# A change to a kernel

A Trainium2 kernel in Tile. Each change is traced through the code before it is run; then its result is given, and at the end why.

## The inputs

From the reference program:

~~~python
kernel_name = 'mk_gnn_preln_d1_gnn_r8_ca77dd'
_drawn_inputs = setup_inputs
def setup_inputs(seed: int=0):
    np.random.seed(seed)
    _w = jnp.asarray
    def _rec_inputs():
        import jax
        import jax.numpy as jnp
        _gk = jax.random.key(seed)
        x = -0.000202 + 1 * jax.random.normal(jax.random.fold_in(_gk, 1), (6250, 128), jnp.float32)
        src = jax.random.randint(jax.random.fold_in(_gk, 2), (200000,), 0, 6250, jnp.int32)
        dst = jnp.minimum((6250 * jax.random.uniform(jax.random.fold_in(_gk, 3), (200000,)) ** 2.0).astype(jnp.int32), 49999)
        _o = jnp.argsort(dst, stable=True)
        src = src[_o]
        dst = dst[_o]
        edge_attr_20 = jax.random.uniform(jax.random.fold_in(_gk, 11), (200000, 20), jnp.float32, 0.0, 1)
        edge_weight1 = jax.random.uniform(jax.random.fold_in(_gk, 13), (200000, 1), jnp.float32, 0.0, 1)
        return (x, src, dst, edge_attr_20, edge_weight1)
    x, src, dst, edge_attr_20, edge_weight1 = _rec_inputs()
    def _L0_gnn_setup():
        import jax, jax.numpy as jnp
        import numpy as np
        N_ATOMS = 6250
        N_PAIRS = 200000
        F = 128
        NF = 128
        RBF = 20
        LOG2 = float(np.log(2.0))
        def shifted_softplus(x):
            return jax.nn.softplus(x) - LOG2
        key = jax.random.key(seed)
        ks = jax.random.split(key, 12)
        inv = lambda n: 1.0 / np.sqrt(n)
        return {'atomic_embedding': jax.random.normal(ks[0], (N_ATOMS, F), jnp.float32), 'pair_indices': jax.random.randint(ks[1], (2, N_PAIRS), 0, N_ATOMS, jnp.int32), 'f_ij': jax.random.uniform(ks[2], (N_PAIRS, RBF), jnp.float32), 'f_ij_cutoff': jax.random.uniform(ks[3], (N_PAIRS, 1), jnp.float32), 'W_in': jax.random.normal(ks[4], (F, NF), jnp.float32) * inv(F), 'W_f1': jax.random.normal(ks[5], (RBF, NF), jnp.float32) * inv(RBF), 'b_f1': jnp.zeros((NF,), jnp.float32), 'W_f2': jax.random.normal(ks[6], (NF, NF), jnp.float32) * inv(NF), 'b_f2': jnp.zeros((NF,), jnp.float32), 'W_o1': jax.random.normal(ks[7], (NF, F), jnp.float32) * inv(NF), 'b_o1': jnp.zeros((F,), jnp.float32), 'W_o2': jax.random.normal(ks[8], (F, F), jnp.float32) * inv(F), 'b_o2': jnp.zeros((F,), jnp.float32)}
    _L0_gnn_all = _L0_gnn_setup()
    _L0_gnn_in = {k: v for k, v in _L0_gnn_all.items() if k in ('W_in', 'W_f1', 'b_f1', 'W_f2', 'b_f2', 'W_o1', 'b_o1', 'W_o2', 'b_o2')}
    del _L0_gnn_all
    return {'x': x, 'src': src, 'dst': dst, 'edge_attr_20': edge_attr_20, 'edge_weight1': edge_weight1, 'L0_gnn_W_in': _L0_gnn_in['W_in'], 'L0_gnn_W_f1': _L0_gnn_in['W_f1'], 'L0_gnn_b_f1': _L0_gnn_in['b_f1'], 'L0_gnn_W_f2': _L0_gnn_in['W_f2'], 'L0_gnn_b_f2': _L0_gnn_in['b_f2'], 'L0_gnn_W_o1': _L0_gnn_in['W_o1'], 'L0_gnn_b_o1': _L0_gnn_in['b_o1'], 'L0_gnn_W_o2': _L0_gnn_in['W_o2'], 'L0_gnn_b_o2': _L0_gnn_in['b_o2']}
def setup_inputs(seed=0):
    import zlib
    import numpy as np
    out = dict(_drawn_inputs(seed))
    spreads = {'L0_gnn_b_f1': (0.0, 0.1),
     'L0_gnn_b_f2': (0.0, 0.1),
     'L0_gnn_b_o1': (0.0, 0.1),
     'L0_gnn_b_o2': (0.0, 0.1)}
    factors = {}
    for name, (base, spread) in spreads.items():
        noise = np.random.default_rng([zlib.crc32(name.encode()), seed]).standard_normal(out[name].shape)
        drawn = base * np.exp(spread * noise) if base else spread * noise
        out[name] = jnp.asarray(drawn.astype(out[name].dtype))
    for name, factor in factors.items():
        out[name] = (out[name] * factor).astype(out[name].dtype)
    return out
~~~

## The kernel

This version passes the check below. Parts that the changes do not touch are left out, as marked.

~~~python
from contextlib import ExitStack
import concourse.bass as bass
import concourse.tile as tile
from concourse import mybir
from concourse._compat import with_exitstack
F32 = mybir.dt.float32
BF16 = mybir.dt.bfloat16
I32 = mybir.dt.int32
I16 = mybir.dt.int16
F16 = mybir.dt.float16
AF = mybir.ActivationFunctionType
ALU = mybir.AluOpType
AX = mybir.AxisListType
PSUM = bass.MemoryType.PSUM
DRAM = bass.MemoryType.DRAM
SP = mybir.EngineType.SP
EPS = 1e-5
P = 128
SC = 1024
SEG = 512
GRP = 16
CAP = 32
BCAP = 16
# ... lines 24 to 34 stand in the diff
    "pm": (1, "D2"), "rem1": (2, "DM"), "rem2": (2, "DR"), "ext": (2, "AX"), "p0": (3, "PE2"), "p1": (3, "PE2"),
    "p2": (4, "PE1"), "p3": (4, "PE1"), "o0": (4, "A0"), "o1": (4, "A0"), "o2": (5, "L"), "o3": (5, "A0"), "rg0": (4, "A1"), "rg1": (5, "A1"),
    "over_pe": (1, "PE1"), "over_out": (1, "PE1"), "over_idx": (5, "DM"), "over_dg": (6, "L"), "over_row": (6, "PE2"),
    "over_eq": (1, "D0"), "over_sum": (8, "PE2"), "over_copy": (1, "A0"), "over_ji": (2, "DM"), "over_int": (3, "AX"),
    "so0": (-4, "D2"), "so1": (-2, "D2"), "so2": (-1, "DR"), "evac": (1, "DM"), "unit": (0, "PE2"), "rk_group": (-6, "DR"),
    "rk_local": (-2, "D2"), "rk_count": (-5, "PE2"), "rk_own": (-4, "D0"), "rk_over": (-2, "PE2"), "rk_slot": (-1, "D1"),
    "stat": (-1, "DR"), "rs0": (0, "AX"), "norm": (0, "D2"), "tp": (1, "PE2"), "relu": (2, "AE"), "mm": (2, "PE1"),
    "x1": (3, "L"), "rm": (3, "D0"), "x2": (3, "A2"), "x3": (4, "DR"), "fmax": (3, "D2"), "f1": (0, "A1"),
    "f2": (0, "D2"), "f3": (1, "A2"), "f4": (1, "D2"), "l_eq": (1, "DM"), "l_count": (2, "PE2"), "l_dup": (1, "D0"),
    "l_scan": (1, "D1"), "l_before": (1, "PE2"), "l_index": (1, "D0"), "l_id": (2, "DR"), "l_place": (4, "PE2"),
    "l_take": (1, "D0"), "l_dg": (0, "AE"), "l_same": (1, "D0"), "l_sum": (1, "PE2"), "l_copy": (1, "L"),
    "l_ji": (1, "DM"), "l_int": (4, "L"),
}
UCLASS = 0
LSHIFT = 0
MAGIC = 12582912.0
BIG = 1024
SW = 16
LEARLY = 12
LLAG = 12
LASTLAG = 5
LCAP = 7
LZERO = (9, 11, 13, 41)
PW = 387
MW = 388
PREP_GAP = 15
TAIL_AHEAD = 6
WIN = 21
WSEG = 256
HB = 64
NR = 3 * WIN
NACC = 4
FPARTS = ((0, 3), (3, 2), (5, 1))
CQ = 16
EARLY_N = 256
ZMAX = 59.5
HALF_AT = 64
@with_exitstack
def tile_gnn(ctx: ExitStack, tc: tile.TileContext, x, fB, cT, srcT, srcr, srci, dstr, win_, wf1, wf2, bias, bo1c, wo1,
             wo2, consts, ident, cmap, out, n_edges):
    nc = tc.nc
    N = out.shape[0]
    NP = x.shape[0]
    NB, RB, BE = fB.shape
    EP = NB * BE
    KF = 6 * RB
    K1 = KF + 3
    FE = RB * BE // P
    NSC = EP // SC
    HALF = NSC // 2
    spread = big(NSC)
    NCH = -(-n_edges // P)
    NQ = -(-NCH // 4)
    NPT = NP // P
    groups = node_groups(NP)
    tgroups = [(g * 512, min(4, (NP - g * 512) // P)) for g in range(-(-NP // 512))]
    NG = len(groups)
    caps = base_caps(NP, NSC)
    ACC_R = NP + P
    GN = NP // GRP
    ZR = 10 if ACC_R % 10 == 0 else 1
    ZEARLY = 3
    K1_END, K2_END, K3_END = 0, 16, 100
    Z2, Z3 = range(ZR), range(14, 14 + 3 * ZR, 3)
    mpq = sorted_quads(NQ)
    mpi = {q: n for n, q in enumerate(mpq)}
    rounds = unit_rounds(mpq)
    uslots = unit_slots(rounds)
    units = {i for us in uslots for i in us}
    mbufs = [max(len(qs) + sum(q > qs[-1] and q + 4 <= us[2 * j + 1] for q in mpq) for qs, us in zip(rounds, uslots))
             for j in range(2)]
    splain = [q for q in range(NQ) if q not in mpi]
    plain = {q: n for n, q in enumerate(splain)}
    NS = len(splain)
    SR = -(-NS // 2)
    LB, LE = listed(NS) if spread else (0, 0)
    CE = min(128, EP // P) if spread else EP // P
    CB = min(4 * NS + 64, EP // P) if spread else 0
    lend = splain[LE - 1] if LE else 0
    scat = [0] * (NQ + 60)
# ... lines 115 to 133 left out
    wk = edge.enter_context(tc.tile_pool(name="wk", bufs=2))
    sp_ = edge.enter_context(tc.tile_pool(name="sp", bufs=4))
    ps = edge.enter_context(tc.tile_pool(name="ps", bufs=2, space=PSUM))
# ... lines 137 to 165 left out
    iotw = cp.tile([P, GN // 2 + SLOTS], F16, name="iot")
    iot = iotw[:, GN // 2:]
# ... lines 168 to 246 left out
        hps = ps.tile([P, 4, P], F32, tag="B", name="hps", bufs=4)
# ... lines 248 to 257 left out
        xps = ps.tile([P, 4, P], F32, tag="B", name="xps", bufs=4)
# ... lines 259 to 388 left out
        t = ps.tile([P, 512], F32, tag="B", name="lcnt", bufs=4)
# ... lines 390 to 394 left out
    def l_dup(w, g):
        if g == 0:
            lst["dup", w] = sp_.tile([P, 4 * SW], F32, tag="ldup", name="ldup", bufs=2)
        gg = (LB + SW * w) // 4 + g
        nc.vector.tensor_scalar(lst["dup", w][:, 16 * g:16 * g + 16], lst.pop(("cnt", gg))[:, :16], wgt2, None,
                                op0=ALU.is_ge)
    def l_scan(w):
        n = 4 * wsize[w]
        dup = lst["dup", w][:, :n]
        j = sp_.tile([P, 4 * SW], F32, tag="lj", name="lj", bufs=1)[:, :n]
        nc.vector.tensor_tensor_scan(j, dup, dup, 0.0, op0=ALU.add, op1=ALU.max)
        jd = sp_.tile([P, 4 * SW], BF16, tag="ljd", name="ljd", bufs=1)[:, :n]
        nc.vector.tensor_tensor(jd, j, dup, op=ALU.mult)
        tot = sp_.tile([P, 1], BF16, tag="ltot", name="ltot", bufs=1)
        nc.vector.tensor_copy(tot, j[:, n - 1:])
        lst["j", w], lst["jd", w], lst["tot", w] = j, jd, tot
    def l_before(w):
        t = ps.tile([P, 512], F32, tag="B", name="lpre", bufs=4)
        nc.tensor.matmul(t[:, 0:1], tri, lst.pop(("tot", w)), start=True, stop=True)
        lst["pre", w] = t
    def l_index(w):
        n0 = 4 * (LB + SW * w)
        n = 4 * wsize[w]
        dup, j, pre = lst.pop(("dup", w))[:, :n], lst.pop(("j", w)), lst.pop(("pre", w))[:, 0:1]
        row = sp_.tile([P, 4 * SW], F32, tag="lrow", name="lrow", bufs=1)[:, :n]
        nc.vector.tensor_scalar(row, j, pre, None, op0=ALU.add)
        oh = sp_.tile([P, P + LCAP + 1], BF16, tag="loh", name="loh", bufs=1)
        nc.vector.tensor_scalar(oh[:, :P + LCAP], iotl, pre, None, op0=ALU.is_equal)
        bad = sp_.tile([P, 4 * SW], F32, tag="lbad", name="lbad", bufs=1)[:, :n]
        nc.vector.tensor_scalar(bad, row, float(P), None, op0=ALU.is_gt)
        nc.vector.scalar_tensor_tensor(bad, j, float(LCAP), bad, op0=ALU.is_gt, op1=ALU.max)
        nc.vector.tensor_scalar(row, row, float(l_base(w) - 1), None, op0=ALU.add)
        nc.vector.scalar_tensor_tensor(j, row, trash, bad, op0=ALU.subtract, op1=ALU.mult)
        nc.vector.tensor_tensor(row, row, j, op=ALU.subtract)
        nc.vector.tensor_tensor(row, row, dup, op=ALU.mult)
        ji = sp_.tile([P, 4 * SW], I32, tag="lji", name="lji", bufs=2)[:, :n]
        nc.vector.tensor_tensor(ji, row, srcT_sb[:, n0:n0 + n], op=ALU.max)
        nc.vector.tensor_tensor(dropT[:, n0:n0 + n], bad, dup, op=ALU.mult)
        lst["ji", w], lst["oh", w] = ji, oh
    def l_id(w):
        n0 = 4 * (LB + SW * w)
        jd = lst.pop(("jd", w))
        own = sp_.tile([P, LCAP], F32, tag="lown", name="lown", bufs=1)
        n = 4 * wsize[w]
        t = wk.tile([P, 4 * SW], BF16, tag="lsel", name="lsel", bufs=1)[:, :n]
        for k in range(LCAP):
            nc.vector.scalar_tensor_tensor(t, jd, float(k + 1), srcT_sb[:, n0:n0 + n], op0=ALU.is_equal,
                                           op1=ALU.mult, accum_out=own[:, k:k + 1])
        two = sp_.tile([P, LCAP, 2], BF16, tag="ltwo", name="ltwo", bufs=1)
        nc.vector.tensor_copy(two[:, :, 0], own)
        nc.vector.tensor_tensor(two[:, :, 1], own, two[:, :, 0], op=ALU.subtract)
        lst["two", w] = two
    def l_place(w):
        t = ps.tile([P, 512], F32, tag="B", name="lid", bufs=4)
        oh, two = lst.pop(("oh", w)), lst.pop(("two", w))
        for k in range(LCAP):
            o = LCAP - 1 - k
            nc.tensor.matmul(t[:, 0:2], oh[:, o:o + P], two[:, k], start=(k == 0), stop=(k == LCAP - 1))
        lst["lid", w] = t
    def l_take(w):
        nc.vector.tensor_reduce(idl[:, w:w + 1], lst.pop(("lid", w))[:, 0:2], axis=AX.X, op=ALU.add)
    def l_load(j):
        t_ = wk.tile([P, NACC, P], F32, tag="lm", name="lm", bufs=2)
        lst["m", j] = t_
        for k in range(NACC):
            o = l_base(j)
            nc.sync.dma_start(t_[:, k], accs[k][o:o + P, :])
    def l_start(j):
        mp["L", j] = {"so": idl[:, j:j + 1]}
    def l_dg(j):
        dg = wk.tile([P, P], F32, tag="ldg", name="ldg", bufs=1)
        nc.scalar.mul(dg, idt, idl[:, j:j + 1])
        mp["L", j]["dg"] = dg
    def l_same(j):
        eq = wk.tile([P, P], F32, tag="leq", name="leq", bufs=1)
        nc.vector.tensor_scalar(eq, mp["L", j].pop("row")[:, :P], idl[:, j:j + 1], None, op0=ALU.is_equal)
        mp["L", j]["eq"] = eq
    def l_sum(j):
        t = ps.tile([P, 512], F32, tag="B", name="lsum", bufs=4)
        for k in range(NACC):
            nc.tensor.matmul(t[:, :P], mp["L", j]["eq"], lst["m", j][:, k], start=(k == 0), stop=(k == NACC - 1))
        nc.tensor.matmul(t[:, P:P + 1], mp["L", j]["eq"], wgt, start=True, stop=True)
        mp["L", j]["sum"] = t
    def l_copy(j):
        s = sp_.tile([P, 132], F32, tag="os", name="os", bufs=6)
        nc.scalar.copy(s[:, :P + 1], mp["L", j].pop("sum")[:, :P + 1])
        mp["L", j]["os"] = s
    def l_ji(j):
        jd = sp_.tile([P, 2], F32, tag="ojd", name="ojd", bufs=5)
        nc.vector.tensor_scalar(jd[:, 0:1], idl[:, j:j + 1], trash, None, op0=ALU.subtract)
        nc.vector.scalar_tensor_tensor(jd[:, 1:2], mp["L", j]["os"][:, P:P + 1], wgt2, jd[:, 0:1], op0=ALU.is_lt,
                                       op1=ALU.mult)
        mp["L", j]["jd"] = jd
    def nchunks(q):
        return min(4, NCH - 4 * q)
    def s2_pe_x(q):
        wn = loads[q // 2][2]
        j = q % 2
        xg = ps.tile([P, 4, P], F32, tag="A", name="xg", bufs=4)
        W = ps.tile([P, 4, P], F32, tag="A", name="W", bufs=4)
        a, b = j * HB, (1 - j) * HB
        nc.tensor.matmul(W.rearrange("p c f -> p (c f)"), onesb[b:b + HB],
                         b2rep[b:b + HB].rearrange("k c f -> k (c f)"), start=True, stop=False)
        for c in range(4):
            nc.tensor.matmul(xg[:, c, :], st[q]["oh"][a:a + NR, c * P:(c + 1) * P], wn[a:a + NR, c * P // seg_of(q // 2), :],
                             start=True, stop=True)
        st[q]["xg"] = xg
        st[q]["W"] = W
    def s2_pe_w(q):
        W = st[q]["W"]
        for c in range(4):
            nc.tensor.matmul(W[:, c, :], st[q]["a"][:, c * P:(c + 1) * P], w2, start=False, stop=(c == 3))
    def s2_copy(q):
        xc = wk.tile([P, 4, P], F32, tag="xc", name="xc")
        for c in range(4):
            nc.scalar.mul(xc[:, c, :], st[q]["xg"][:, c, :], late["c", q // CQ][:, 4 * (q % CQ) + c:4 * (q % CQ) + c + 1])
        st[q]["xc"] = xc
    def s2_m(q):
        if q in mpi:
            m = part_new(q)
        elif plainq(q):
            m = ms[plain[q] % 2]
        else:
            m = sp_.tile([P, 4, 132], F32, tag="s", name="s", bufs=6)
        nc.vector.tensor_tensor(m[:, :, :P], st[q]["W"], st[q]["xc"], op=ALU.mult)
        st[q]["m"] = m
    def s3_pe(q):
        if not plainq(q):
            return
        m = st[q]["m"]
        st[q]["p"] = []
        for h in range(2):
            pp = ps.tile([P, 2, 256], F32, tag="B", name="pp", bufs=4)
            for c in range(2):
                k = 2 * h + c
                nc.tensor.matmul(pp[:, c, :129], st[q]["eq"][:, k, :], m[:, k, :129], start=True, stop=True)
            st[q]["p"].append(pp)
    def s3_copy(q, h):
        if not plainq(q):
            return
        if h == 0:
            st[q]["s"] = sp_.tile([P, 4, 132], F32, tag="s", name="s", bufs=6)
        nc.scalar.copy(st[q]["s"][:, 2 * h:2 * h + 2, :129], st[q]["p"][h][:, :, :129])
    def s3_idx(q):
        if not plainq(q):
            return
        s = st[q]["s"]
        jf = sp_.tile([P, 4], F32, tag="jf", name="jf")
        g = plain[q] // 4
        if late.get("jg") != g:
            late["jg"] = g
            late["jd"] = sp_.tile([P, 16], F32, tag="jd", name="jd", bufs=2)
            n16 = min(16, 4 * NS - 16 * g)
            nc.vector.tensor_scalar(late["jd"][:, :n16], srcT_sb[:, 16 * g:16 * g + n16], trash, None,
                                    op0=ALU.subtract)
        k = 4 * (plain[q] % 4)
        jd = late["jd"][:, k:k + 4]
        nc.vector.scalar_tensor_tensor(jf, s[:, :, 128], wgt2, jd, op0=ALU.is_lt, op1=ALU.mult)
        st[q]["jf"] = jf
    def s3_ji(q):
        if not plainq(q):
            return
        ji = sp_.tile([P, 4], I32, tag="ji", name="ji", bufs=6)
        nc.scalar.activation(ji, st[q]["jf"], AF.Identity, bias=trash)
        st[q]["ji"] = ji
    def acc_of(k):
        if k < K1_END:
            return 0
# ... lines 563 to 577 left out
    def rank_group(r):
        qs = mpq[RKQ * r:RKQ * r + RKQ]
        nc4 = 4 * len(qs)
        srcf = wk.tile([P, 4 * RKQ], F32, tag="srcf", name="srcf", bufs=1)
        o = 4 * (NS + RKQ * r)
        nc.vector.tensor_scalar(srcf[:, :nc4], srcT_sb[:, o:o + nc4], float(GN // 2), None, op0=ALU.subtract)
        srcf = srcf[:, :nc4]
        cnt = wk.tile([P, 4 * RKQ], F32, tag="cnt", name="cnt", bufs=1)[:, :nc4]
        nc.vector.tensor_scalar(cnt, srcf, 1.0 / GN, 0.5 / GN, op0=ALU.mult, op1=ALU.add)
# ... lines 587 to 591 left out
        rk[r] = {"G": G[:, :nc4], "n": nc4, "qs": qs, "srcf": srcf, "cnt": cnt}
    def rank_local(r):
        nc4 = rk[r]["n"]
        ext = exts[r % 2]
        nc.vector.scalar_tensor_tensor(ext[:, :nc4, 1], rk[r]["cnt"], float(-GN), rk[r]["srcf"], op0=ALU.mult,
# ... lines 597 to 616 left out
        t = ps.tile([P, 512], F32, tag="B", name="rkp", bufs=4)
# ... lines 618 to 622 left out
        nc.vector.tensor_reduce(rank, rk[r]["ps"][:, :n * GRP].rearrange("p (x g) -> p x g", g=GRP), axis=AX.X,
                                op=ALU.max)
# ... lines 625 to 628 left out
        t = ps.tile([P, 512], F32, tag="B", name="rko", bufs=4)
# ... lines 630 to 646 left out
        nc.vector.tensor_copy(dropT[:, o:o + n], tn)
        rk[r] = {"pos": pos, "ext": rk[r]["ext"]}
    def perm_oh(q):
        r, j = divmod(mpi[q], RKQ)
        pm = pg.tile([P, 4, SLOTS], BF16, tag="pm", name="pm")
        for c in range(4):
            nc.vector.tensor_scalar(pm[:, c], iotp, rk[r]["pos"][:, 4 * j + c:4 * j + c + 1], None,
                                    op0=ALU.is_equal)
        mp.setdefault(q, {})["pm"] = pm
    def high(t):
        return t.bitcast(BF16)[:, :, 1::2]
    def part_new(q):
        mp.setdefault(q, {})["pt"] = pg.tile([P, 4, MW], F32, tag="pt", name="pt")
        return mp[q]["pt"]
    def part_rem(q, k):
        pt = mp[q]["pt"]
        a = pt[:, :, (k - 1) * P:k * P]
        nc.vector.tensor_tensor(pt[:, :, k * P:(k + 1) * P], a, high(a), op=ALU.subtract)
        if k == 2:
            del st[q]
    def part_ext(q):
        r, j = divmod(mpi[q], RKQ)
        nc.scalar.copy(mp[q]["pt"][:, :, 3 * P:MW], rk[r]["ext"][:, 4 * j:4 * j + 4])
    def permute(q, k):
        h, s = divmod(k, 2)
        t = ps.tile([P, 512], F32, tag="B", name="pq", bufs=4)
        for c in (2 * h, 2 * h + 1):
            nc.tensor.matmul(t[:, :MW], mp[q]["pm"][:, c, s * P:(s + 1) * P], high(mp[q]["pt"][:, c:c + 1, :MW])[:, 0],
                             start=(c == 2 * h), stop=(c == 2 * h + 1))
        mp[q]["q", k] = t
    def perm_out(q, k):
        h, s = divmod(k, 2)
        if s == 0:
            mp[q]["sg", h] = wk.tile([P, 2, MW], BF16, tag="eq", name="sg", bufs=4)
        nc.scalar.copy(mp[q]["sg", h][:, s], mp[q].pop(("q", k))[:, :MW])
    def regroup(q, h):
        sg = mp[q].pop(("sg", h))
        for j in range(2):
            if h == 0:
                mp[q]["ms", j] = wk.tile([P, 2, MW], BF16, tag=f"ms{j}", name="mst", bufs=mbufs[j])
            nc.sync.dma_start(mp[q]["ms", j][h::2].rearrange("p s f -> p (s f)"),
                              sg[j * HB:(j + 1) * HB].rearrange("p s f -> p (s f)"))
    def over_pe(q):
        qs = mpq[mpi[q] // 2 * 2:mpi[q] + 1]
        t = ps.tile([P, 512], F32, tag="B", name="po", bufs=4)
        for p in qs:
            for c in range(4):
                nc.tensor.matmul(t[:, :PW], mp[p]["pm"][:, c, GRP * BCAP:], high(mp[p]["pt"][:, c:c + 1, :PW])[:, 0],
                                 start=(p == qs[0] and c == 0), stop=(p == q and c == 3))
        mp[q]["po"] = t
    def over_out(q):
        nc.scalar.copy(mos[mpi[q] // 2 % 2][:, :PW], mp[q].pop("po")[:, :PW])
    def over_idx(q):
        mo = mos[mpi[q] // 2 % 2]
        so = sp_.tile([P, 1], F32, tag="ovs", name="ovs", bufs=5)
        nc.vector.scalar_tensor_tensor(so, mo[:, PW - 1:PW], float(GN), mo[:, PW - 2:PW - 1], op0=ALU.mult, op1=ALU.add)
        mp[q]["so"] = so
    def over_dg(q):
        jd = sp_.tile([P, 2], F32, tag="ojd", name="ojd", bufs=5)
        nc.scalar.activation(jd[:, 0:1], mp[q]["so"], AF.Identity, bias=off)
        mp[q]["jd"] = jd
    def over_row(q):
        t = ps.tile([P, 512], F32, tag="B", name="orow", bufs=4)
        if q in mpi:
            mo = mos[mpi[q] // 2 % 2]
            for k in range(2):
                nc.tensor.matmul(t[:, :P], mo[:, PW - 2 + k:PW - 1 + k].to_broadcast([P, P]), unit2[:, k],
                                 start=(k == 0), stop=(k == 1))
        else:
            nc.tensor.matmul(t[:, :P], onesf, mp[q]["dg"], start=True, stop=True)
        mp[q]["row"] = t
    def over_eq(q):
        eq = wk.tile([P, P], BF16, tag="oeq", name="oeq", bufs=1)
        nc.vector.tensor_scalar(eq, mp[q].pop("row")[:, :P], mp[q]["so"], None, op0=ALU.is_equal)
        mp[q]["eq"] = eq
    def over_sum(q):
        t = ps.tile([P, 512], F32, tag="B", name="osum", bufs=4)
        mo = mos[mpi[q] // 2 % 2]
        nc.tensor.matmul(t[:, :P + 4], mp[q]["eq"], mo[:, 2 * P:], start=True, stop=False)
        nc.tensor.matmul(t[:, :P], mp[q]["eq"], mo[:, P:2 * P], start=False, stop=False)
        nc.tensor.matmul(t[:, :P], mp[q]["eq"], mo[:, :P], start=False, stop=True)
        mp[q]["sum"] = t
    def over_copy(q):
        s = sp_.tile([P, 132], F32, tag="os", name="os", bufs=6)
        nc.scalar.copy(s[:, :P + 4], mp[q].pop("sum")[:, :P + 4])
        mp[q]["os"] = s
    def over_ji(q):
        s, jd = mp[q]["os"], mp[q]["jd"]
        nc.vector.scalar_tensor_tensor(jd[:, 1:2], s[:, P + 3:P + 4], wgt2, jd[:, 0:1], op0=ALU.is_lt, op1=ALU.mult)
    def over_int(q):
        ji = sp_.tile([P, 1], I32, tag="oji", name="oji", bufs=5)
        nc.scalar.activation(ji, mp[q]["jd"][:, 1:2], AF.Identity, bias=trash)
        mp[q]["ji"] = ji
    def over_scatter(q):
        scatter(mp[q]["os"][:, :P], mp[q]["ji"][:, 0:1])
# ... lines 742 to 748 stand in the diff
    un = {}
    def unit_pe(r, s, half):
        if half == 0:
            un[r, s] = []
            for g in range(4):
                t = ps.tile([P, 512], F32, tag="A" if r == len(rounds) - 1 and s % 2 else "B", name="un", bufs=4)
                un[r, s].append(t)
        ts = un[r, s]
        qs = rounds[r]
        n = (len(qs) + 1) // 2
        for q in qs[n:] if half else qs[:n]:
            for k in range(3):
                for g in range(4):
                    v = slice(g * CAP, (g + 1) * CAP)
                    nc.tensor.matmul(ts[g][:, :GN], mp[q]["ms", s // 2][v, s % 2, k * P:(k + 1) * P], mp[q]["oh"][v],
                                     start=(q == qs[0] and k == 0), stop=(q == qs[-1] and k == 2))
    def unit(r, s, i):
        unit_pe(r, s, 0)
        if first <= i < NQ:
            s2_pe_x(i)
        unit_pe(r, s, 1)
    def unit_evac(r, s):
        for g, t in enumerate(un.pop((r, s))):
            o = (8 * (s % 2) + 4 * (s // 2) + g) * GN
            v = accT[:, o:o + GN]
            if r == 0:
                nc.vector.tensor_copy(v, t[:, :GN])
            else:
                nc.vector.tensor_tensor(v, t[:, :GN], v, op=ALU.add)
    def s3_scatter(q):
        if q in mpi:
            return
        if plainq(q):
            for c in range(nchunks(q)):
                scatter(st[q]["s"][:, c, :P], st[q]["ji"][:, c:c + 1])
        else:
            w, k = divmod(plain[q] - LB, SW)
            for c in range(nchunks(q)):
                scatter(st[q]["m"][:, c, :P], lst["ji", w][:, 4 * k + c:4 * k + c + 1], l_base(w) + P)
        del st[q]
    idx = {}
    late = {}
    def load_idx(s, lo, hi, tag, **kw):
        dst_sb = pg.tile([HALF, hi - lo], I32, tag=tag, name="dst_sb", **kw)
        nc.sync.dma_start(dst_sb, dstr[s * HALF:(s + 1) * HALF, lo:hi])
        idx[s, lo] = dst_sb
    def c_load(b):
        n = min(4 * CQ, EP // P - 4 * CQ * b)
        t_ = ld.tile([P, 4 * CQ], F32, tag="cb", name="cb", bufs=2)
        nc.sync.dma_start(t_[:, :n], cT[:, 4 * CQ * b:4 * CQ * b + n])
        late["c", b] = t_
    def src_cols(a, b):
        t_ = wk.tile([P, b - a], I32, tag="lm", name="srci", bufs=2)
        nc.sync.dma_start(t_, srcT[:, a:b])
        late["srci", a] = t_
    def src_narrow(a, b, eng):
        eng.tensor_copy(srcT_sb[:, a:b], late["srci", a])
    def src_rows(tag, cast_tag):
        src_i = pg.tile([SR, SC], I32, tag=tag, name="src_i")
        nc.sync.dma_start(src_i, srci[:SR, :])
        late["src_i"] = src_i, cast_tag
    def src_cast(eng):
        src_i, tag = late.pop("src_i")
        s16 = pg.tile([SR, SC], I16, tag=tag, name="s16")
        eng.tensor_copy(s16, src_i)
        nc.sync.dma_start(src16[:SR, :], s16)
    with tc.manual_schedule():
        nc.scalar.preload_act_table_set("natural_log_exp_and_others")
        nc.gpsimd.memset(zero, 0.0)
        nc.gpsimd.iota(iotw, pattern=[[1, GN // 2 + SLOTS]], base=-(GN // 2), channel_multiplier=0, allow_small_or_imprecise_dtypes=True)
        fts = []
        for i in range(2):
            ft_ = cp.tile([P, 2 * SC], BF16, name=f"ft{i}")
            fts.append(ft_)
            nc.gpsimd.memset(ft_[96:P, :], 1.0)
        for j in range(ZEARLY):
            zero_piece(nc.gpsimd, 0, j)
        xt_load(0)
        nc.scalar.dma_start(con, consts)
        fb_load(0)
# ... lines 829 to 916 left out
        def consts_later():
# ... lines 918 to 920 left out
            nc.vector.tensor_scalar(unit2[:, 1], iot[:, :P], lane, float(GN), op0=ALU.is_equal, op1=ALU.mult)
            for mo_ in mos:
                nc.vector.tensor_copy(mo_[:, PW:PW + 1], wgt)
            nc.vector.tensor_scalar(iotl, iotw[:, GN // 2:GN // 2 + P + LCAP], float(LCAP - 1), None, op0=ALU.subtract)
# ... lines 925 to 1013 left out
            bps = ps.tile([P, 4, P], F32, tag="B", name="bps", bufs=4)
# ... lines 1015 to 1025 left out
            t_ = ps.tile([P, 512], F32, tag="B", name="gps", bufs=4)
# ... lines 1027 to 1035 left out
            t_ = ps.tile([P, 512], F32, tag="B", name="lps", bufs=4)
# ... lines 1037 to 1047 left out
            tp = ps.tile([P, 4, P], F32, tag="B", name="rtp", bufs=4)
# ... lines 1049 to 1186 left out
        for r, us in enumerate(uslots):
            for s, k in enumerate(us):
                for h in range(3):
                    d, point = AT[f"so{h}"]
# ... lines 1191 to 1197 left out
        first = min(2, NQ) if spread else 0
        for q in range(first):
# ... lines 1200 to 1203 left out
        for q in range(first):
# ... lines 1205 to 1208 left out
        if first and mpq:
            rank_group(0)
            rank_local(0)
        for q in range(first):
            s2_m(q)
        if first and mpq:
            rank_count(0)
        for q in range(first):
            s1_eq(q)
        if first and mpq:
            rank_own(0)
        for q in range(first):
# ... lines 1221 to 1226 left out
        if first and mpq:
            rank_over(0)
            rank_slot(0)
        s1_pe(first)
        for i in range(max(NQ + 7, last + 22, r0_end + 2, lend + 24)):
# ... lines 1232 to 1235 left out
            if first <= i < NQ:
                s1_oh(i)
            run(i, "D1")
            if first <= i - 1 < NQ:
                s1_eq(i - 1)
            run(i, "PE0")
            if first <= i - 1 < NQ and i - 1 not in units:
                s2_pe_x(i - 1)
            if first <= i and i + 1 < NQ:
                s1_pe(i + 1)
            if first <= i - 1 < NQ:
                s2_pe_w(i - 1)
            run(i, "PEZ")
            if first <= i < NQ:
# ... lines 1250 to 1254 left out
            if first <= i - 3 < NQ and not full[i - 1]:
# ... lines 1256 to 1258 left out
            if first <= i - 4 < NQ:
                s3_ji(i - 4)
            run(i, "A1")
            if first <= i - 1 < NQ:
# ... lines 1263 to 1265 left out
            if first <= i - 1 < NQ:
                s2_m(i - 1)
            if first <= i - 3 < NQ:
# ... lines 1269 to 1272 left out
            if first <= i - 2 < NQ:
# ... lines 1274 to 1280 left out
            if first <= i - 4 < NQ and plainq(i - 4):
                s3_scatter(i - 4)
            if first <= i - 2 < NQ and i - 2 not in mpi and not plainq(i - 2):
# ... lines 1284 to 1366 left out
            pp = ps.tile([P, 132], F32, tag="B", name="fpp", bufs=4)
# ... lines 1368 to 1420 left out
            if g < WARM:
                nc.scalar.copy(oT[:, :T], tl[g]["tp"][:, :T])
            else:
                nc.vector.tensor_tensor(tiles(oT, T), tiles(tl[g]["tp"], T), nodes(accT, o, T), op=ALU.add)
            tl[g]["oT"] = oT.rearrange("p t f -> p (t f)")
        def t_z(g):
            w = tails[g][1] * P
            if g < WARM:
                nc.tensor.matmul(tl[g]["z"][:, :w], wo1_sb, tl[g]["oT"][:, :w], start=False, stop=True)
                return
            z = pt.tile([P, 512], F32, tag="z", name="tz", bufs=4)
            nc.tensor.matmul(z[:, :w], wo1_sb, tl[g]["oT"][:, :w], start=True, stop=True)
            tl[g]["z"] = z
        def t_ln(g):
            w = tails[g][1] * P
            z = tl[g]["z"]
            e = tk.tile([P, 512], F32, tag="e", name="te")
            nc.scalar.activation(e[:, :w], z[:, :w], AF.Abs, bias=bo1_sb)
            nc.scalar.activation(e[:, :w], e[:, :w], AF.Exp, scale=-1.0)
            l = tk.tile([P, 512], F32, tag="l", name="tl")
            nc.scalar.activation(l[:, :w], e[:, :w], AF.Ln, bias=half, scale=0.5)
            tl[g]["l"] = l
        def t_act(g):
            w = tails[g][1] * P
            a = tk.tile([P, 512], F32, tag="a", name="ta")
            nc.vector.scalar_tensor_tensor(a[:, :w], tl[g]["z"][:, :w], nbo1, tl[g]["l"][:, :w], op0=ALU.max,
                                           op1=ALU.add)
            tl[g]["act"] = a
        def t_y(g):
            y = pt.tile([P, 4, P], F32, tag="y", name="ty")
            for t in range(tails[g][1]):
                nc.tensor.matmul(y[:, t, :], tl[g]["act"][:, t * P:(t + 1) * P], wo2_sb, start=True, stop=True)
            tl[g]["y"] = y
        def t_out(g):
            o, T, xg, t0 = tails[g]
            w = T * P
            y = tk.tile([P, 4, P], F32, tag="yo", name="yo")
            nc.vector.tensor_tensor(y[:, :T], tl[g]["y"][:, :T], xl[xg][:, t0:t0 + T], op=ALU.add)
            if N - o >= w:
                nc.sync.dma_start(rows(out, o, T), wide(y[:, :T], T))
            else:
                n = min(T, 2)
                for h in range(T // n):
                    b = o + h * n * P
                    full, rest = divmod(min(max(N - b, 0), n * P), n)
                    if full:
                        nc.sync.dma_start(out[b:b + full * n, :].rearrange("(p t) f -> p t f", t=n),
                                          y[:full, h * n:(h + 1) * n])
                    if rest:
                        nc.sync.dma_start(out[b + full * n:b + full * n + rest, :].rearrange("(p t) f -> p t f", p=1),
                                          y[full:full + 1, h * n:h * n + rest])
            del tl[g]
        for g in range(min(TAIL_AHEAD, TG)):
            for k in (1, 2, 3):
                t_load(g, k)
        for g in range(WARM):
            t_own(g)
        for j in range(-1, TG + 4):
            if TAIL_AHEAD <= j + TAIL_AHEAD < TG:
                for k in (1, 2, 3):
                    t_load(j + TAIL_AHEAD, k)
            if j + 1 < TG:
                t_sum1(j + 1)
                t_sum2(j + 1)
            if 0 <= j < TG:
                t_tp(j)
            if 0 <= j - 1 < TG:
                t_cp(j - 1)
                t_z(j - 1)
            if 0 <= j - 3 < TG:
                t_act(j - 3)
                t_y(j - 3)
            if 0 <= j - 1 < TG:
                t_ln(j - 1)
            if 0 <= j - 4 < TG:
                t_out(j - 4)
def sorted_quads(nq):
    qs, q = [], MP0
    while q < nq - MPEND:
        qs.append(q)
# ... lines 1501 to 1509 stand in the diff
    end = rounds[-1][-1]
    grouped = {q for qs in rounds for q in qs}
    out, used = [], set()
    for r, qs in enumerate(rounds):
        a = qs[-1] + ULAG
        last = r == len(rounds) - 1
        step = 2 if last else min(RND // 2, (rounds[r + 1][-1] - qs[-1]) / 4)
        us = []
        for s in range(4):
            i = a - int(-s * step)
            if not last and not UCLASSES[UCLASS](i, grouped) and UCLASSES[UCLASS](i + 1, grouped):
                i += 1
            while i in used:
                i += 1
            used.add(i)
            us.append(i)
        out.append(us)
    return out
def listed(ns):
    return LEARLY, ns // 4 * 4
def unit_its(qs):
    return {i for us in unit_slots(unit_rounds(qs)) for i in us}
def clear(i, busy, n=1):
    while any(i + k in busy for k in range(n)):
        i += 1
    return i
def node_groups(n):
    first = min(EARLY_N, n)
    return [(0, first // P)] + [(o, min(2, (n - o) // P)) for o in range(first, n, 256)]
def big(n_sc):
    return n_sc >= 64
def prep_start(g):
    busy = unit_its(sorted_quads(4 * PREP_GAP * (g + 8)))
    return clear(7 + PREP_GAP * (g - 1), busy, 2) - 1
def base_caps(n, n_sc):
    groups = node_groups(n)
    caps = []
    for s in range(n_sc):
        ready = n
        if big(n_sc) or s < 2:
            for g in range(1, len(groups)):
                if prep_start(g) + 3 >= 2 * s - 4:
                    ready = groups[g][0]
                    break
        caps.append(ready - WIN)
    return caps
def _layout(inputs):
    import numpy as np
    p = "L0_gnn_"
    x = np.asarray(inputs["x"])
    src, dst = np.asarray(inputs["src"]), np.asarray(inputs["dst"])
    f, c = np.asarray(inputs["edge_attr_20"]), np.asarray(inputs["edge_weight1"])
    n, e = x.shape[0], src.shape[0]
    rb = f.shape[1]
    be = 4 * SC
    np_ = -(-n // P) * P
    ep = -(-e // be) * be
    pad = ep - e
    xp = np.pad(x, ((0, np_ - n), (0, 0)))
    fp = np.pad(f, ((0, pad), (0, 0)))
    srcp = np.concatenate([src, (np.arange(pad) * (n // P) % n).astype(src.dtype)])
    dstp = np.pad(dst, (0, pad), mode="edge")
    n_sc = ep // SC
    caps = np.array(base_caps(np_, n_sc), np.float32)
    lane = np.arange(P)
    con = np.zeros((P, 16), np.float32)
    con[:, 0] = lane % HB // 3
    con[:, 1] = np.power(3.0, 63.0 - lane)
    con[:, 2] = 2.0 * con[:, 1]
    con[:, 3] = np_ + lane
    con[:, 4] = 0.5
    con[:, 13] = lane
    con[:, 14] = np_ // GRP // 2 - con[:, 3]
    con[:6 * rb, 15] = 1.0 / 6
    con[6 * rb:6 * rb + 3, 15] = 1.0 / 3
    nch = -(-e // P)
    nq = -(-nch // 4)
    mq = sorted_quads(nq)
    order = [q for q in range(nq) if q not in mq] + mq + list(range(nq, ep // P // 4))
    cols = np.array([4 * q + c for q in order for c in range(4)])
# ... lines 1590 to 1635 left out
~~~

## The check

Each version is built for the chip and then run in the instruction-level simulator with its race detector on. The run must end, and the outputs must be finite and agree with the reference within bounds. A version can fail by a data race, a semaphore race, a deadlock, NaN or inf, wrong values, a read of memory that it has not written, or a refusal by the build. The simulator fills memory that was never written with NaN and refuses most reads of bytes that still belong to an earlier tile. Tile gives a tile its slot at its first write; tiles of one tag take their slots in the order in which the code first writes them, while other ready work may be reordered; a deadlock over slots is found when the kernel is built.

## Change 1, to the kernel above

~~~diff
--- before.py
+++ after.py
@@ -24,11 +24,10 @@
 OVC = 128
 SLOTS = GRP * BCAP + OVC
 MP0 = 2
-MPGAPS = tuple(1 if k in (45, 93, 140, 187) else 2 for k in range(200))
+MPGAPS = tuple(1 if k in (62, 126) else 2 for k in range(200))
 MPEND = 1
 RND = 8
-RFIRST = 4
-RLAST = 2
+RLAST = 3
 RKQ = 8
 ULAG = 7
 AT = {
@@ -742,7 +741,7 @@
     def unit_oh(r, s, h):
         qs = rounds[r]
         for q in qs[h * len(qs) // 3:(h + 1) * len(qs) // 3]:
-            so = wk.tile([P, GN], BF16, tag="so", name="so", bufs=RND + RLAST)
+            so = wk.tile([P, GN], BF16, tag="so", name="so", bufs=RND + 2)
             w = mp[q]["ms", s // 2][:, s % 2].bitcast(F32)
             nc.vector.tensor_scalar(so, iotw[:, :GN], w[:, 3 * P // 2:3 * P // 2 + 1], None, op0=ALU.is_equal)
             mp[q]["oh"] = so
@@ -1501,9 +1500,8 @@
         q += MPGAPS[(len(qs) - 1) % len(MPGAPS)]
     return qs
 def unit_rounds(qs):
-    first, qs = ([qs[:RFIRST]], qs[RFIRST:]) if len(qs) > RFIRST else ([], qs)
     n = max(1, (len(qs) + RND - 1 - RLAST) // RND)
-    return first + [qs[RND * r:RND * (r + 1)] for r in range(n - 1)] + [qs[RND * (n - 1):]]
+    return [qs[RND * r:RND * (r + 1)] for r in range(n - 1)] + [qs[RND * (n - 1):]]
 UCLASSES = (lambda i, g: i in g and i - 3 not in g, lambda i, g: i in g, lambda i, g: i not in g,
             lambda i, g: True, lambda i, g: i not in g and i - 3 not in g)
 def unit_slots(rounds):
~~~

### Trace

1. Diff, in order.
 - `MPGAPS`: gaps of 1 now at 62 and 126 instead of 45, 93, 140 and 187. This moves the sorted quads and every index derived from `mpq`.
 - `RFIRST` goes and `RLAST` becomes 3. Both set round sizes, unit slots and `mbufs`.
 - `unit_oh`: tag `so` has `bufs=RND + 2`, that is 10. `RND + RLAST` was also 10 before, so the count is unchanged.
 - `unit_rounds`: the short first round goes.

2. Sizes. NP = 6272, EP = 49·4096 = 200704, NSC = 196, NCH = 1563, NQ = 391, and `spread` is true. `sorted_quads` starts at 2 and stops below 390. Before, q_k = 2+2k minus up to 4, giving 196 quads. After, 2k−2 < 388 gives k = 0..194: 195 quads, the last being 388. `order` in the layout calls the same function, so host and kernel columns agree.

3. Rounds. Before: 4 split off, 192 left, n = (192+7−2)//8 = 24, last round 192−184 = 8. After: n = (195+7−3)//8 = 24, rounds 0..22 hold 8 each, last round 195−184 = 11 quads. The last round grows from 8 to 11.

4. Does `mbufs` cover this? A middle round has slots last+7, +11, +15, +19, apart from class shifts. With the class shift, `q + 4 <= us[1]` adds 4 quads and `us[3]` 8, giving 12 and 16 buffers. The last round needs 11 for either j and no later quad exists. The formula is computed from the new rounds, so `ms0` and `ms1` are covered without material growth.

5. Round 0. `unit_evac` copies for `r == 0` and adds otherwise. Round 0 still evacuates all four s, so every column of `accT` still gets its copy before a later round adds to it. The lines using `r0_end` and `WARM` are partly left out; nothing printed fixes the old first-round length.

6. `so` in ordinary rounds. Eight quads split 2, 3, 3 over h. Slots are mostly four iterations apart, and `so0` is at −4, so there at most 8+2 = 10 tiles live around the preceding unit. Ten buffers suffice exactly.

7. `so` in the last round. `a` = 388+7 = 395 and `step` = 2, so the slots are 395, 397, 399, 401. Eleven quads split `qs[0:3]`, `qs[3:7]`, `qs[7:11]`, that is 3, 4, 4. The AT offsets −4, −2, −1 give for s=0: 3 tiles at 391, 4 at 393, 4 at 394. By these offsets alone, the first 3 of s=1 would come at 393. By the end of 393 ten tiles would then have been written. At 394 four more would then be written, for 14, before the s=0 unit at 395. By the same offsets, the old round of 8 would have had 2+3+3 plus 2 of s=1, exactly 10 at that point.

8. Can the eleventh tile get a slot? The oldest tiles are `oh` of `qs[0..2]`, s=0. Their only readers are `ts[g]... mp[q]["oh"][v]` in `unit_pe(r, s, 0)` at 395, `"unit": (0, "PE2")`, later in the code. Even without the s=1 tiles, one unit needs 11 live tiles before its first matmul, against 10 slots.

9. Could the Tensor engine run ahead? Half 0 reads only six tiles, already written, and freeing them would supply the four slots. This holds only if the matmuls can start while the Vector queue is stopped at 394. The code stands in `tc.manual_schedule()`, which keeps each engine's instructions in the order written, so every later Vector instruction stands behind that write.

10. What do those matmuls need? For s=0 the `un` tiles use tag `B`, `bufs=4`, and the first quad writes g = 0..3, so all four slots must be free. Late overflow work uses the same tag: `over_row` (offset 6, PE2; 388+6 = 394 if counted from the quad) takes one, and its reader `over_eq` on Vector follows at a D0 point. Its registration is left out. If it stands so, `un` waits for `over_eq`, which waits behind the `so` write, which waits for the unit: a closed ring. Where the order is taken as written, step 8 alone closes it, since the release lies after the allocation.

11. Other queues. `s2_pe_x` no longer runs at 395 because `first <= i < NQ` fails, so it neither helps nor blocks. No operand changes its engine, dtype or memory, and the DMAs of `regroup` keep their shapes.

12. Weighing. Renumbering and round 0 show no fault in the printed lines. The shortage in `so` is arithmetic: 11 quads against 10 slots, with the releasing matmuls after the allocation. The forecast is a slot deadlock, most likely found at build; the remaining doubt is whether Tensor work could slip ahead of the stalled write.

Verdict before the run: it deadlocks (chance of passing: 8 in 100).

### Result

The version deadlocked.

~~~text
DeadlockException: Deadlock detected!
Tile un_39682 (needed by I-39686, InstMatmult from kernel.py::762) is waiting for a slot of tag 'B' of pool 'ps' (bufs=4); all of that tag's slots are held by orow_39668, un_39679, un_39680, un_39681.
Tile so_39662 (needed by I-39663, InstTensorScalarPtr from kernel.py::746) is waiting for a slot of tag 'so' (without tag= or offset=, a tile's tag is its name) of pool 'wk' (bufs=10); all of that tag's slots are held by so_39565, so_39567, so_39569, so_39642, so_39644, so_39646, so_39648, so_39656, so_39658, so_39660.
If the tiles on a line above must be live at the same time, raise bufs= for their tag or give some of them another tag.
  line 1630, in kernel: with tile.TileContext(nc) as tc:
~~~

## Trying a fix

Step 8 found it, with the ring of step 10: so_39662 lacks a slot among `bufs=10`, while un_39682 waits behind orow_39668 and three `un` tiles. `RLAST = 3` with the literal `RND + 2` set it off. The repair tried here lets a whole 11-quad round fit.

~~~diff
--- before.py
+++ after.py
@@ -742,5 +742,5 @@
         qs = rounds[r]
         for q in qs[h * len(qs) // 3:(h + 1) * len(qs) // 3]:
-            so = wk.tile([P, GN], BF16, tag="so", name="so", bufs=RND + 2)
+            so = wk.tile([P, GN], BF16, tag="so", name="so", bufs=RND + RLAST)
             w = mp[q]["ms", s // 2][:, s % 2].bitcast(F32)
             nc.vector.tensor_scalar(so, iotw[:, :GN], w[:, 3 * P // 2:3 * P // 2 + 1], None, op0=ALU.is_equal)
~~~

Eleven slots hold the last round's 3 + 4 + 4 tiles, so the Vector queue can likely reach `over_eq`, release `orow` and let the unit start. The extra slot costs 392 × 2 = 784 bytes per partition, padded to 800, and the pool total is not visible. If the next slice's first three tiles precede `over_eq`, fourteen would be needed; the tile numbers in the message suggest that they come later. Chance of passing: 70 in 100.

The patched version passed the check.

The run confirms that eleven `so` slots let the build order the whole program and the outputs pass; the patched version was not run on a chip. The patch cures the fault for the check, at the price of one more 800-byte slot per partition. The forecast's path through `over_eq` guesses at left-out registration lines, and a pass does not prove it. No other printed tag has `RLAST` in its `bufs`; `ms0` and `ms1` follow it only through `mbufs`.

## Why change 1 failed

The rule, from the message and the code: when more tiles are written ahead of their reader than their tag has slots, that reader must not wait for work behind the blocked write. Before the change, `bufs=RND + RLAST` tied the pool to the largest last round that `unit_rounds` allows, and the last round held only 8 quads. The literal `RND + 2` cut that tie just as `RLAST` grew.

On a chip. The build stops while the instructions are being ordered, so no program exists and nothing reaches a chip.

The trace in hindsight. The trace's forecast was right, by the real cause. Steps 3 and 8 counted the shortage. Step 10's ring rested on left-out registration lines; the message confirms the slot held by `orow`, while the wait on the Vector queue remains inferred.

Step 10, "step 8 alone closes it", holds only where one written order binds all engines together, and that is not so here, since `tc.manual_schedule()` orders each engine by itself: the message shows three `un` tiles holding slots while a `so` write waits, so the unit's Tensor work was already being placed. Step 8's "one unit needs 11 live tiles before its first matmul" is false: the first matmul reads one `so` tile, and half 0 reads six, as step 9 says.

Step 7, "for 14", rests on left-out scheduling lines. The message shows ten held and one waiting, and the patched version passed with 11 slots. That does not settle where the three tiles of the next slice stand: they may come later, or wait while the unit frees slots.

Step 12's doubt about Tensor work slipping ahead is settled by the wait for tag `B`.

To carry over. When a change enlarges a round whose tiles are all written before the unit that reads them, recompute the largest round against the tag's `bufs`, then check whether the readers can start early or need a slot that a later instruction on the blocked queue must free.
